# A change to a kernel

A Trainium2 kernel in Tile for eight cores. Each change is traced through the code before it is run; then its result is given, and at the end why.

## The inputs

From the reference program:

~~~python
kernel_name = 'mk_macaron_d1_jaxref_r8_9f22a4'
_drawn_inputs = setup_float32
def setup_float32(seed: int=0):
    np.random.seed(seed)
    _w = jnp.asarray
    def _L0_attn_setup():
        import jax, jax.numpy as jnp
        import numpy as np
        N_HEAD = 32
        ROPE_BASE = 10000.0
        def _rope_cos_sin(T, n_elem, dtype):
            theta = 1.0 / ROPE_BASE ** (jnp.arange(0, n_elem, 2, dtype=dtype) / n_elem)
            seq_idx = jnp.arange(T, dtype=dtype)
            idx_theta = jnp.outer(seq_idx, theta)
            idx_theta2 = jnp.concatenate([idx_theta, idx_theta], axis=-1)
            return (jnp.cos(idx_theta2), jnp.sin(idx_theta2))
        def _apply_rope(x, cos, sin):
            d2 = x.shape[-1] // 2
            rot = jnp.concatenate([-x[..., d2:], x[..., :d2]], axis=-1)
            return x * cos + rot * sin
        key = jax.random.key(0)
        k1, k2, k3, k4 = jax.random.split(key, 4)
        B, T, C = (1, 256, 512)
        s_in = 1.0 / np.sqrt(C)
        return {'x': jax.random.normal(k1, (B, T, C), jnp.float32), 'w_attn': jax.random.normal(k2, (3 * C, C), jnp.float32) * s_in, 'w_proj': jax.random.normal(k3, (C, C), jnp.float32) * s_in, 'adapter_wte': jax.random.normal(k4, (10, C), jnp.float32), 'gating': jnp.ones((1,), jnp.float32)}
    _L0_attn_in = _L0_attn_setup()
    def _L0_ffn_setup():
        import jax, jax.numpy as jnp
        import numpy as np
        HIDDEN = 512
        INTER = 1376
        def _ternary_quantize(w):
            scale = jnp.mean(jnp.abs(w))
            return jnp.clip(jnp.round(w / scale), -1.0, 1.0) * scale
        key = jax.random.key(0)
        kx, kg, ku, kd = jax.random.split(key, 4)
        x = jax.random.normal(kx, (2, 256, HIDDEN), dtype=jnp.float32)
        w_gate = _ternary_quantize(jax.random.normal(kg, (INTER, HIDDEN), dtype=jnp.float32) * 0.02)
        w_up = _ternary_quantize(jax.random.normal(ku, (INTER, HIDDEN), dtype=jnp.float32) * 0.02)
        w_down = _ternary_quantize(jax.random.normal(kd, (HIDDEN, INTER), dtype=jnp.float32) * 0.02)
        return {'x': x, 'w_gate': w_gate, 'w_up': w_up, 'w_down': w_down}
    _L0_ffn_in = _L0_ffn_setup()
    _d = {'L0_attn_x': _L0_attn_in['x'], 'L0_attn_w_attn': _L0_attn_in['w_attn'], 'L0_attn_w_proj': _L0_attn_in['w_proj'], 'L0_attn_adapter_wte': _L0_attn_in['adapter_wte'], 'L0_attn_gating': _L0_attn_in['gating'], 'L0_ffn_w_gate': _L0_ffn_in['w_gate'], 'L0_ffn_w_up': _L0_ffn_in['w_up'], 'L0_ffn_w_down': _L0_ffn_in['w_down']}
    _x0 = _d['L0_attn_x']
    _d['L0_attn_x'] = jax.random.normal(jax.random.fold_in(jax.random.key(0), 1), (4, 512, 512), dtype=_x0.dtype)
    del _x0
    return _d
def setup_float32(seed=0):
    import zlib
    import numpy as np
    out = dict(_drawn_inputs(seed))
    spreads = {}
    factors = {}
    for name, (base, spread) in spreads.items():
        noise = np.random.default_rng([zlib.crc32(name.encode()), seed]).standard_normal(out[name].shape)
        drawn = base * np.exp(spread * noise) if base else spread * noise
        out[name] = jnp.asarray(drawn.astype(out[name].dtype))
    for name, factor in factors.items():
        out[name] = (out[name] * factor).astype(out[name].dtype)
    return out
def setup_inputs():
    return {k: jnp.asarray(v).astype(jnp.bfloat16) for k, v in setup_float32(0).items()}
~~~

## The kernel

This version passes the check below.

~~~python
import numpy as np
import ml_dtypes
import concourse.bass as bass
import concourse.tile as tile
from concourse import mybir
from concourse.libnrt import (
    PhysicalAddress,
    get_dma_mask_from_physical,
    logical_to_physical_core_id,
)
BF = mybir.dt.bfloat16
F32 = mybir.dt.float32
I8 = mybir.dt.int8
ALU = mybir.AluOpType
AF = mybir.ActivationFunctionType
AX = mybir.AxisListType
LIMIT = 16.0 * 64.0**2
HF = 0.5 - 2.0**-17
I_TILES = [i * 128 for i in range(8)] + [992, 1120, 1248]
def input_shard_spec():
    return {"L0_attn_x": (("core_a", "core_b"), None, None)}
def _consts():
    ident = np.eye(128)
    r = np.arange(128)
    rot = r[:, None] == (r[None, :] ^ 8)
    mav = (r[:, None] // 16) == (r[None, :] // 16)
    tri = r[None, :] >= r[:, None]
    sel = np.zeros((128, 128))
    for a in range(10):
        sel[a, a::16] = 1
    par = np.stack([(r // 16) % 2 == 0, (r // 16) % 2 == 1], 1)
    ones = np.zeros((128, 2, 32))
    ones[:, 0, 0:16] = 1
    ones[:, 1, 16:32] = 1
    theta = 1.0 / 10000.0 ** (np.arange(0, 16, 2, dtype=np.float32) / np.float32(16))
    ang = np.outer(np.arange(512, dtype=np.float32), theta.astype(np.float32)).astype(np.float32)
    ang = np.concatenate([ang, ang], -1)
    cos, sin = np.cos(ang).T, np.sin(ang).T
    sgn = np.where(np.arange(16) < 8, -1.0, 1.0)[:, None]
    low = np.where(r[None, :] <= r[:, None], 3e38, -3e38)
    blk = r[:, None] // 16 == np.arange(32)[None, :]
    parts = [
        ident, rot, np.tile(cos, (8, 1)), np.tile(sin * sgn, (8, 1)), mav, tri, sel, par, ones.reshape(128, 64), low, blk
    ]
    names = ["ident", "rot", "cos", "sin", "mav", "tri", "sel", "par", "ones", "low", "blk"]
    offs, o = {}, 0
    for n, p in zip(names, parts):
        offs[n] = (o, o + p.shape[1])
        o += p.shape[1]
    return np.concatenate([p.astype(np.float32) for p in parts], 1).astype(ml_dtypes.bfloat16), offs
def kernel(tc, ins, outs):
    nc = tc.nc
    x, w_attn, w_proj = ins["L0_attn_x"], ins["L0_attn_w_attn"], ins["L0_attn_w_proj"]
    adapter, gating = ins["L0_attn_adapter_wte"], ins["L0_attn_gating"]
    w_gate, w_up, w_down = ins["L0_ffn_w_gate"], ins["L0_ffn_w_up"], ins["L0_ffn_w_down"]
    out = outs[0]
    cdata, coff = _consts()
    cdram = nc.inline_tensor(cdata, name="cdata")
    from contextlib import ExitStack
    with ExitStack() as es:
        P = es.enter_context(tc.sbuf_pool(name="persist", bufs=1))
        W = es.enter_context(tc.sbuf_pool(name="work", bufs=2))
        PR = es.enter_context(tc.sbuf_pool(name="probs", bufs=11))
        ordered = {
            mybir.EngineType.PE,
            mybir.EngineType.Activation,
            mybir.EngineType.DVE,
            mybir.EngineType.Pool,
            mybir.EngineType.SP,
        }
        pT = es.enter_context(tc.psum_pool(name="pT", bufs=2))
        pS = es.enter_context(tc.psum_pool(name="pS", bufs=2))
        pC = es.enter_context(tc.psum_pool(name="pC", bufs=2))
        def T(shape, dt=BF, name=None):
            return P.tile(shape, dt, name=name)
        xn_in = [T([128, 2, 4, 128], name=f"xn_in{p}") for p in range(2)]
        y_in = [T([128, 2, 2, 128], name=f"y_in{p}") for p in range(2)]
        every = [T([128, 8, 512], name=f"every{p}") for p in range(2)]
        part1 = ExitStack()
        part1.enter_context(tc.manual_schedule(engines=ordered))
        consts = T([128, cdata.shape[1]], name="consts")
        cid = coff["rot"][0]
        def C(n, rows=128):
            a, b = coff[n]
            return consts[0:rows, a:b]
        ident = C("ident")
        wrm = T([128, 512], name="wrm")
        nc.vector.memset(wrm[:], 0.0)
        neghalf = T([128, 1], F32, name="neghalf")
        nc.vector.memset(neghalf[:], -0.5)
        euler = T([128, 1], F32, name="euler")
        nc.vector.memset(euler[:], 2.718281828459045)
        onesf = T([128, 128], name="onesf")
        nc.vector.memset(onesf[:], 1.0)
        nhf = T([128, 1], F32, name="nhf")
        nc.vector.memset(nhf[:], -HF)
        dummy = T([1, 1], F32, name="dummy")
        ha = nc.scalar.partition_id() % 2
        xt = T([128, 2, 512], name="xt")
        for p in range(2):
            nc.scalar.dma_start(out=xt[:, p, :], in_=x[0, bass.ds(ha * 128 + p * 256, 128), :])
        nc.scalar.dma_start(out=consts[:, 0:cid], in_=cdram[:, 0:cid])
        nc.scalar.activation(out=dummy[:], in_=neghalf[0:1, :], func=AF.Silu)
        wgT = T([128, 4, 1376], name="wgT")
        wuT = T([128, 4, 1376], name="wuT")
        wdT = T([128, 11, 512], name="wdT")
        def load_gu(i0, i1):
            for w, t in ((w_gate, wgT), (w_up, wuT)):
                nc.sync.dma_start_transpose(out=t[:, :, i0:i1], in_=w[i0:i1, :])
        def load_d(a, n):
            i0 = I_TILES[a]
            nc.sync.dma_start_transpose(out=wdT[:, a : a + n, :], in_=w_down[:, i0 : i0 + n * 128])
        load_gu(0, 256)
        load_gu(256, 512)
        load_gu(512, 1024)
        load_d(0, 4)
        load_gu(1024, 1376)
        load_d(4, 4)
        load_d(8, 3)
        hs = nc.sync.partition_id() % 2
        waT = T([128, 3, 4, 256], name="waT")
        wvT = waT[:, 2]
        for w in (1, 0, 2):
            nc.sync.dma_start_transpose(out=waT[:, w], in_=w_attn[bass.ds(hs * 256 + w * 512, 256), :])
        nc.sync.dma_start(out=consts[:, cid:], in_=cdram[:, cid:])
        ad = T([10, 512], name="ad")
        nc.sync.dma_start(out=ad[:], in_=adapter[:, :])
        gt = T([128, 1], name="gt")
        nc.sync.dma_start(out=gt[:], in_=gating.rearrange("(a b) -> a b", a=1).broadcast_to([128, 1]))
        wp = T([128, 4, 512], name="wp")
        nc.sync.dma_start(out=wp[:], in_=w_proj.rearrange("(b p) c -> p b c", p=128))
        def layernorm_T(src, dst, src2=None):
            st = W.tile([128, 6], F32, name="st")
            mv = W.tile([128, 2], F32, name="mv")
            rs = W.tile([128, 1], F32, name="rs")
            xn = W.tile([128, 512], BF, name="xn")
            nc.vector.bn_stats(out=st[:], in_=src)
            nc.vector.bn_aggr(out=mv[:], in_=st[:])
            nc.vector.tensor_scalar(rs[:], mv[:, 1:2], 1e-5, None, op0=ALU.add)
            nc.gpsimd.tensor_tensor(out=rs[:], in0=rs[:], in1=neghalf[:], op=ALU.pow)
            yield
            nc.vector.tensor_scalar(xn[:], src if src2 is None else src2, mv[:, 0:1], rs[:], op0=ALU.subtract, op1=ALU.mult)
            ps = pT.tile([128, 4, 128], BF, name="ptx", tag="pT")
            for k in range(4):
                nc.tensor.transpose(ps[:, k, :], xn[:, k * 128 : k * 128 + 128], ident)
            yield
            nc.vector.tensor_copy(out=dst, in_=ps[:])
        def run(*gens):
            gens = list(gens)
            while gens:
                for g in list(gens):
                    if next(g, StopIteration) is StopIteration:
                        gens.remove(g)
        def ffn_mm(its, xnT, nt, pool, cols=None):
            ps = pool.tile([128, len(its), 2, nt], F32, name="gu", tag="pS" if pool is pS else "pT")
            for c in cols or (slice(0, nt),):
                for a, it in enumerate(its):
                    i0 = I_TILES[it]
                    for w, wt in enumerate((wgT, wuT)):
                        for k in range(4):
                            nc.tensor.matmul(
                                ps[:, a, w, c],
                                lhsT=wt[:, k, i0 : i0 + 128],
                                rhs=xnT(k, c),
                                start=k == 0,
                                stop=k == 3,
                            )
            return ps
        def ffn_act(ps, its, nt):
            q = len(its)
            shp = [128, q, nt]
            nm = f"{q * nt}"
            s = W.tile(shp, F32, name="silu", tag="silu" + nm)
            v = W.tile(shp, F32, name="vv", tag="vv" + nm)
            c = W.tile(shp, F32, name="clip", tag="clip" + nm)
            w8 = W.tile(shp, I8, name="w8", tag="w8" + nm)
            g, u = ps[:, :, 0, :], ps[:, :, 1, :]
            nc.scalar.activation(out=s[:], in_=g, func=AF.Silu, scale=1.0 / 128)
            nc.vector.tensor_tensor(out=v[:], in0=s[:], in1=u, op=ALU.mult)
            nc.vector.tensor_scalar(c[:], v[:], -HF, 0.0, op0=ALU.add, op1=ALU.max)
            nc.vector.scalar_tensor_tensor(out=w8[:], in0=v[:], scalar=HF, in1=c[:], op0=ALU.add, op1=ALU.min)
            return w8
        def ffn_body(groups, mm, nt, iq, down):
            w8s = []
            for i in range(len(groups) + 2):
                if i < len(groups):
                    w8s.append(ffn_act(mm(i), groups[i], nt))
                if 1 <= i <= len(groups):
                    its = groups[i - 1]
                    nc.scalar.mul(out=iq[:, its[0] : its[0] + len(its), :], in_=w8s[i - 1][:], mul=128.0)
                if i >= 2:
                    down(groups[i - 2])
                yield
        def ffn_out(ps, resid, dst, half=None, n=512):
            c = W.tile([128, n], F32, name="clip2", tag=f"clip2{n}")
            w8 = W.tile([128, n], I8, name="w82", tag=f"w82{n}")
            nc.scalar.activation(out=c[:], in_=ps, func=AF.Relu, bias=nhf[:], scale=1.0)
            nc.vector.scalar_tensor_tensor(out=w8[:], in0=ps, scalar=HF, in1=c[:], op0=ALU.add, op1=ALU.min)
            yield
            nc.vector.scalar_tensor_tensor(out=dst, in0=w8[:], scalar=0.5, in1=resid, op0=ALU.mult, op1=ALU.add)
            if half is not None:
                yield
                nc.scalar.mul(out=half, in_=w8[:], mul=0.5)
        IT_PAIRS = [[0, 1], [2, 3], [4, 5], [6, 7], [8, 9], [10]]
        warm = pS.tile([128, 512], F32, name="warm", tag="pS")
        for i in range(12):
            nc.tensor.matmul(warm[:], lhsT=wrm[:, 0:128], rhs=wrm[:], start=True, stop=True)
        xnT1 = T([128, 4, 2, 128], name="xnT1")
        run(*[layernorm_T(xt[:, p, :], xnT1[:, :, p, :]) for p in range(2)])
        nc.gpsimd.memset(every[0][:].bitcast(F32), 0.0)
        nc.gpsimd.memset(every[1][:].bitcast(F32), 0.0)
        vz = T([128, 4, 8, 96], name="vz")
        nc.gpsimd.memset(vz[:].bitcast(F32), 0.0)
        pa = [T([128, 32, 16], name=f"pa{p}") for p in range(2)]
        for p in range(2):
            nc.gpsimd.memset(pa[p][:].bitcast(F32), 0.0)
        nc.gpsimd.memset(wdT[0:32, 8, :], 0.0)
        iq1 = [T([128, 11, 128], name=f"iq1{t}") for t in range(2)]
        x1 = T([128, 2, 512], F32, name="x1")
        acc = [pC.tile([128, 512], F32, name=f"down{t}", tag="pC") for t in range(2)]
        w8s, pools = {}, [0]
        def M(t, i):
            pools[0] += 1
            pool = pS if pools[0] % 2 else pT
            w8s[t, i] = ffn_mm(IT_PAIRS[i], lambda k, c: xnT1[:, k, t, c], 128, pool)
        def A(t, i):
            w8s[t, i] = ffn_act(w8s[t, i], IT_PAIRS[i], 128)
        def U(t, i):
            M(t, i)
            A(t, i)
        def V(t, i):
            its = IT_PAIRS[i]
            nc.scalar.mul(out=iq1[t][:, its[0] : its[0] + len(its), :], in_=w8s.pop((t, i))[:], mul=128.0)
        def D(t, *pairs):
            for i in pairs:
                for it in IT_PAIRS[i]:
                    nc.tensor.matmul(
                        acc[t][:], lhsT=iq1[t][:, it, :], rhs=wdT[:, it, :], start=it == 0, stop=it == 10
                    )
        U(0, 0), U(0, 1), V(0, 0), U(1, 0), V(0, 1), U(1, 1), V(1, 0), U(0, 2), V(1, 1), U(0, 3), V(0, 2)
        D(0, 0, 1), U(1, 2), V(0, 3), U(0, 4), V(1, 2), U(0, 5), V(0, 4), U(1, 3), V(0, 5)
        D(0, 2, 3), U(1, 4), V(1, 3), D(0, 4, 5)
        def me(arm):
            lg = arm.logical
            base = lg - lg % 8
            phys = lambda r: logical_to_physical_core_id(base + r, arm.node_id_4, trn_type="TRN2")
            return lg % 8, phys
        def masks(ps, pds):
            taken, res = 0, []
            per = 16 // len(pds)
            for pd in pds:
                free = get_dma_mask_from_physical(ps, pd) & ~taken
                mine = [e for e in range(16) if free >> e & 1][:per]
                assert len(mine) == per, (ps, pd, free)
                m = sum(1 << e for e in mine)
                taken |= m
                res.append(m)
            return res
        def transfer(src, dst, pd, mask, sem):
            pa = PhysicalAddress.from_phys(pd)
            return bass.RemoteDMATransfer(
                dma_engine_mask=mask,
                srcs=[src],
                dsts=[bass.Dst(dst, rid=pa.rid, pnc=pa.pnc, write_sem=sem)],
            )
        def pair_send(parts, sem, acquire):
            for arm in tc.SwitchCoreId([mybir.EngineType.Pool], n=128):
                rank, phys = me(arm)
                h = rank % 2
                ps = phys(rank)
                members = [rank - h, rank - h + 1]
                ms = masks(ps, [phys(m) for m in members])
                trs = []
                for dh, (m, mask) in enumerate(zip(members, ms)):
                    src, dst = parts(h, dh)
                    trs.append(transfer(src, dst, phys(m), mask, sem.sem))
                cc.remote_dma_fused(trs)
            cc.wait_inc(sem, 16, acquire=[acquire])
        xnT2 = [T([128, 4, 128], name=f"xnT2{p}") for p in range(2)]
        wpT = T([128, 4, 512], name="wpT")
        def wp_T():
            for k2 in range(2):
                ps = pT.tile([128, 2, 4, 128], BF, name="ptw", tag="pT")
                for k in range(2):
                    for b in range(4):
                        kk = 2 * k2 + k
                        nc.tensor.transpose(ps[:, k, b, :], wp[:, b, kk * 128 : kk * 128 + 128], ident)
                nc.scalar.copy(out=wpT[:, 2 * k2 : 2 * k2 + 2, :], in_=ps[:].rearrange("p k b o -> p k (b o)"))
                yield
        def send_xn(p):
            pair_send(lambda h, dh: (xnT2[p][:], xn_in[p][:, h]), cc.sems[p], xn_in[p][:])
        half1 = T([128, 2, 512], name="half1")
        out0, out1 = (ffn_out(acc[p][:], xt[:, p, :], x1[:, p, :], half1[:, p, :] if p else None) for p in range(2))
        ln0, ln1 = (layernorm_T(x1[:, p, :], xnT2[p][:]) for p in range(2))
        adT = T([128, 4, 10], name="adT")
        akb = T([128, 2, 8, 16], name="akb")
        av = T([10, 256], name="av")
        avb = T([128, 2, 128], name="avb")
        def adapter_kv():
            ps = pT.tile([128, 4, 16], BF, name="ptad", tag="pT")
            for kc in range(4):
                nc.tensor.transpose(ps[:, kc, 0:10], ad[:, kc * 128 : kc * 128 + 128], ident[0:10, 0:10])
            nc.vector.tensor_copy(out=adT[:], in_=ps[:, :, 0:10])
            yield
            psk = pT.tile([128, 2, 10], F32, name="psk", tag="pT")
            for c in range(2):
                for kc in range(4):
                    nc.tensor.matmul(
                        psk[:, c, :],
                        lhsT=waT[:, 1, kc, c * 128 : c * 128 + 128],
                        rhs=adT[:, kc, :],
                        start=kc == 0,
                        stop=kc == 3,
                    )
            nc.vector.memset(akb[:], 0.0)
            for c in range(2):
                nc.vector.tensor_tensor(
                    out=akb[:, c, :, 0:10],
                    in0=psk[:, c, :].unsqueeze(1).broadcast_to([128, 8, 10]),
                    in1=C("mav").rearrange("p (h a) -> p h a", h=8)[:, :, 0:10],
                    op=ALU.mult,
                )
            yield
            psv = pT.tile([128, 256], F32, name="psv", tag="pT")
            for kc in range(4):
                nc.tensor.matmul(psv[0:10], lhsT=adT[:, kc, :], rhs=wvT[:, kc], start=kc == 0, stop=kc == 3)
            nc.vector.tensor_scalar(av[:], psv[0:10], gt[0:10], None, op0=ALU.mult)
            yield
            psv2 = pT.tile([128, 2, 128], F32, name="psv2", tag="pT")
            nc.tensor.matmul(psv2[:], lhsT=C("sel", 10), rhs=av[:], start=True, stop=True)
            nc.vector.tensor_tensor(
                out=avb[:], in0=psv2[:], in1=C("mav").unsqueeze(1).broadcast_to([128, 2, 128]), op=ALU.mult
            )
            yield
        q8 = T([128, 2, 512], name="q8")
        kz = T([128, 2, 2, 512], name="kz")
        parf = T([128, 2], F32, name="parf")
        sqs = T([128, 2, 2, 512], name="sqs")
        ones = C("ones").rearrange("p (a b) -> p a b", a=2)
        tri = C("tri")
        yT = [T([128, 2, 2, 128], name=f"yT{p}") for p in range(2)]
        paT = [T([128, 2, 256], name=f"paT{p}") for p in range(2)]
        def vproj(p):
            xi = xn_in[p]
            for b in range(2):
                ps = pT.tile([128, 8, 2, 16], F32, name="psv_", tag="pT")
                for kc in range(4):
                    nc.tensor.matmul(ps[:], lhsT=xi[:, b, kc, :], rhs=wvT[:, kc], start=kc == 0, stop=kc == 3)
                dst = vz[:, 2 * p + b].rearrange("p a (e y) -> p a e y", e=2)
                (nc.vector.tensor_copy if p else nc.scalar.copy)(out=dst[:, :, :, 0:16], in_=ps[:])
                yield
        def qk(p, w):
            xi = xn_in[p]
            tok = slice(p * 256, p * 256 + 256)
            ps = pT.tile([128, 2, 256], F32, name="psqk", tag="pT")
            for c in range(2):
                for kc in range(4):
                    nc.tensor.matmul(
                        ps[:, c, :],
                        lhsT=waT[:, w, kc, c * 128 : c * 128 + 128],
                        rhs=xi[:, :, kc, :],
                        start=kc == 0,
                        stop=kc == 3,
                    )
            raw = W.tile([128, 2, 256], BF, name="raw")
            nc.scalar.copy(out=raw[:], in_=ps[:])
            if p:
                nc.gpsimd.tensor_tensor(out=sqs[:, 1 - w, :, tok], in0=raw[:], in1=raw[:], op=ALU.mult)
            else:
                nc.scalar.activation(out=sqs[:, 1 - w, :, tok], in_=raw[:], func=AF.Square)
            yield
            ps2 = pT.tile([128, 2, 256], F32, name="psrot", tag="pT")
            nc.tensor.matmul(ps2[:], lhsT=C("rot"), rhs=raw[:], start=True, stop=True)
            t1 = W.tile([128, 2, 256], BF, name="t1")
            t2 = W.tile([128, 2, 256], BF, name="t2")
            cos, sin = (C(n)[:, tok].unsqueeze(1).broadcast_to([128, 2, 256]) for n in ("cos", "sin"))
            (nc.gpsimd if p or not w else nc.vector).tensor_tensor(out=t1[:], in0=raw[:], in1=cos, op=ALU.mult)
            nc.vector.tensor_tensor(out=t2[:], in0=ps2[:], in1=sin, op=ALU.mult)
            if w == 0:
                nc.vector.tensor_tensor(out=q8[:, :, tok], in0=t1[:], in1=t2[:], op=ALU.add)
            else:
                nc.vector.tensor_tensor(out=t1[:], in0=t1[:], in1=t2[:], op=ALU.add)
                nc.vector.tensor_scalar(kz[:, :, 0, tok], t1[:], C("par")[:, 0:1], None, op0=ALU.mult)
                if p:
                    nc.vector.tensor_scalar(kz[:, :, 1, tok], t1[:], C("par")[:, 1:2], None, op0=ALU.mult)
                else:
                    nc.scalar.activation(out=kz[:, :, 1, tok], in_=t1[:], func=AF.Copy, scale=parf[:, 1:2])
            yield
        def adapter_attn(p):
            ps = pT.tile([128, 2, 16, 16], F32, name="psas", tag="pT")
            for b in range(2):
                for c in range(2):
                    nc.tensor.matmul(
                        ps[:, b, 8 * c : 8 * c + 8, :],
                        lhsT=q8[:, c, (2 * p + b) * 128 : (2 * p + b + 1) * 128],
                        rhs=akb[:, c],
                        start=True,
                        stop=True,
                    )
            s = ps[:].rearrange("p b h a -> p (b h) a")[:, :, 0:10]
            mx = W.tile([128, 32], F32, name="amx")
            e = W.tile([128, 32, 10], F32, name="aexp")
            nc.vector.tensor_reduce(out=mx[:], in_=s, axis=AX.X, op=ALU.max)
            nc.vector.tensor_tensor(
                out=e[:], in0=s, in1=mx[:].unsqueeze(2).broadcast_to([128, 32, 10]), op=ALU.subtract
            )
            yield
            nc.scalar.activation(out=e[:], in_=e[:], func=AF.Exp, scale=512.0**-0.5)
            sm = W.tile([128, 32], F32, name="asum")
            yield
            nc.vector.tensor_reduce(out=sm[:], in_=e[:], axis=AX.X, op=ALU.add)
            nc.vector.reciprocal(out=sm[:], in_=sm[:])
            nc.vector.tensor_tensor(
                out=pa[p][:, :, 0:10], in0=e[:], in1=sm[:].unsqueeze(2).broadcast_to([128, 32, 10]), op=ALU.mult
            )
            yield
            pst = pT.tile([128, 2, 2, 128], BF, name="ptpa", tag="pT")
            for b in range(2):
                for c in range(2):
                    nc.tensor.transpose(
                        pst[:, c, b, :],
                        pa[p][:, b * 16 + c * 8 : b * 16 + c * 8 + 8, :].rearrange("p h a -> p (h a)"),
                        ident,
                    )
            nc.vector.tensor_copy(out=paT[p][:], in_=pst[:].rearrange("p c b q -> p c (b q)"))
            yield
        ssm = T([64, 2, 2], F32, name="ssm")
        flag = T([1, 1], mybir.dt.int32, name="flag")
        esc = T([128, 2], F32, name="esc")
        guard = {}
        def bounds(p):
            ps = pT.tile([64, 2, 256], F32, name="ssq", tag="pT")
            for w in range(2):
                for c in range(2):
                    nc.tensor.matmul(
                        ps[32 * c : 32 * c + 32, w, :],
                        lhsT=C("blk"),
                        rhs=sqs[:, w, c, p * 256 : p * 256 + 256],
                        start=True,
                        stop=True,
                        tile_position=(0, 32 * c),
                    )
            nc.vector.tensor_reduce(out=ssm[:, p, :], in_=ps[:], axis=AX.X, op=ALU.max)
        def decide(p):
            b2 = W.tile([64, 2], F32, name="b2")
            ok = W.tile([64, 1], BF, name="ok")
            if p:
                nc.vector.tensor_tensor(out=b2[:], in0=ssm[:, 0, :], in1=ssm[:, 1, :], op=ALU.max)
            bb = b2 if p else ssm[:, 0, :]
            nc.vector.tensor_scalar(ok[:], bb[:, 0:1], bb[:, 1:2], LIMIT, op0=ALU.mult, op1=ALU.is_le)
            ps = pT.tile([128, 1], F32, name="cnt", tag="pT")
            nc.tensor.matmul(ps[:], lhsT=onesf[0:64, :], rhs=ok[:], start=True, stop=True)
            nc.vector.tensor_scalar(esc[:, p : p + 1], ps[:], 63.5, 0.25, op0=ALU.is_gt, op1=ALU.mult)
            if p:
                nc.vector.tensor_scalar(flag[:], ps[0:1], 63.5, None, op0=ALU.is_lt)
        def load_flag():
            guard["rv"] = nc.values_load(
                flag[:],
                engines=(mybir.EngineType.Pool, mybir.EngineType.PE, mybir.EngineType.DVE),
                min_val=0,
                max_val=1,
                skip_runtime_bounds_check_because="a comparison",
            )
        def exact(p):
            with tc.If(guard["rv"] > 0):
                for b in range(2):
                    for c in range(2):
                        nk = (2 * p + b + 1) * 128
                        q0 = (2 * p + b) * 128
                        acc = pC.tile([128, 128], F32, name="accx", tag="pC")
                        for hd in range(8):
                            m, hi = hd // 2, hd % 2
                            rows = slice(32 * m, 32 * m + 32)
                            ps = pS.tile([128, 512], F32, name="sx", tag="pS")
                            nc.tensor.matmul(
                                ps[:, 0:nk],
                                lhsT=q8[rows, c, q0 : q0 + 128],
                                rhs=kz[rows, c, hi, 0:nk],
                                start=True,
                                stop=True,
                                tile_position=(32 * m, 0),
                            )
                            nc.vector.tensor_tensor(
                                out=ps[:, nk - 128 : nk], in0=ps[:, nk - 128 : nk], in1=C("low"), op=ALU.min
                            )
                            mx = W.tile([128, 1], F32, name="mxx")
                            z = W.tile([128, 1], F32, name="zx")
                            ex = W.tile([128, 512], F32, name="ex", tag="clip2512")
                            pr = W.tile([128, 512], BF, name="prx", tag="xn")
                            nc.vector.tensor_reduce(out=mx[:], in_=ps[:, 0:nk], axis=AX.X, op=ALU.max)
                            nc.vector.tensor_scalar(
                                ex[:, 0:nk], ps[:, 0:nk], mx[:], 0.25, op0=ALU.subtract, op1=ALU.mult
                            )
                            nc.gpsimd.tensor_tensor(
                                out=ex[:, 0:nk], in0=euler[:].broadcast_to([128, nk]), in1=ex[:, 0:nk], op=ALU.pow
                            )
                            nc.vector.tensor_reduce(out=z[:], in_=ex[:, 0:nk], axis=AX.X, op=ALU.add)
                            nc.vector.reciprocal(out=z[:], in_=z[:])
                            nc.vector.tensor_scalar(pr[:, 0:nk], ex[:, 0:nk], z[:], None, op0=ALU.mult)
                            pt = pT.tile([128, 4, 128], BF, name="ptxx", tag="pT")
                            for kb in range(nk // 128):
                                nc.tensor.transpose(pt[:, kb, :], pr[:, kb * 128 : kb * 128 + 128], ident)
                            prT = W.tile([128, 4, 128], BF, name="prT", tag="raw")
                            nc.vector.tensor_copy(out=prT[:, 0 : nk // 128], in_=pt[:, 0 : nk // 128])
                            for kb in range(nk // 128):
                                nc.tensor.matmul(
                                    acc[32 * m : 32 * m + 32, :],
                                    lhsT=vz[:, kb, 4 * c + m, 32 * hi : 32 * hi + 32],
                                    rhs=prT[:, kb, :],
                                    start=hi == 0 and kb == 0,
                                    stop=hi == 1 and kb == nk // 128 - 1,
                                    tile_position=(0, 32 * m),
                                    skip_group_check=True,
                                )
                        ax = W.tile([128, 128], F32, name="ax")
                        nc.vector.tensor_copy(out=ax[:], in_=acc[:])
                        ya = pT.tile([128, 128], F32, name="yax", tag="pT")
                        nc.tensor.matmul(
                            ya[:], lhsT=avb[:, c, :], rhs=paT[p][:, c, b * 128 : b * 128 + 128], start=True, stop=True
                        )
                        nc.vector.tensor_tensor(out=yT[p][:, b, c, :], in0=ax[:], in1=ya[:], op=ALU.add)
        def scores(p, c, u, un):
            e = u % 2
            tot = un[-1][3] + un[-1][2]
            ps = pS.tile([128, 2, 512], F32, name="sc", tag="pS")
            for kb, qs, n, off in un:
                for hi in range(2):
                    m = 2 * (u // 2) + hi
                    rows = slice(32 * m, 32 * m + 32)
                    nc.tensor.matmul(
                        ps[:, hi, off : off + n],
                        lhsT=kz[rows, c, e, kb * 128 : kb * 128 + 128],
                        rhs=q8[rows, c, 256 * p + qs : 256 * p + qs + n],
                        start=True,
                        stop=True,
                        tile_position=(32 * m, 0),
                    )
            pr = PR.tile([128, 2, 512], BF, name="pr")
            nc.scalar.activation(out=pr[:, :, 0:tot], in_=ps[:, :, 0:tot], func=AF.Exp, scale=esc[:, p : p + 1])
            if un[0][0] == 2 * p:
                d = pr[:].rearrange("p h (b x) -> p h b x", x=256)[:, :, :, 0:128]
                nc.vector.tensor_tensor(
                    out=d, in0=d, in1=tri.unsqueeze(1).unsqueeze(1).broadcast_to([128, 2, 2, 128]), op=ALU.mult
                )
            return pr
        def nosync(after, before):
            tc.add_manual_dep(
                after.ins,
                before.ins.name,
                mybir.DependencyInfo(mybir.DependencyClass.NoSync, mybir.DependencyReason.DATA),
                reason="accumulation start",
            )
        firsts = {}
        def pv(p, c, un, prs, nz):
            nkb = 2 * p + 2
            for kb, qs, n, off in un:
                for hi in range(2):
                    for z in range(2):
                        for m in range(4):
                            mm = nc.tensor.matmul(
                                nz[32 * m : 32 * m + 32, z, qs : qs + n],
                                lhsT=ones[:, hi, :] if z else vz[:, kb, 4 * c + m, 32 * hi : 32 * hi + 32],
                                rhs=prs[2 * (m // 2) + hi][:, m % 2, off : off + n],
                                start=kb == 0 and hi == 0 and z == 0,
                                stop=kb == nkb - 1 and hi == 1,
                                tile_position=(0, 32 * m),
                                skip_group_check=True,
                            )
                            if kb == 0 and hi == 0 and z == 0:
                                firsts[p, c, m] = mm
                            else:
                                nosync(mm, firsts[p, c, m])
        def norm(p, c, nz):
            ya = pT.tile([128, 256], F32, name="ya", tag="pT")
            nc.tensor.matmul(ya[:], lhsT=avb[:, c, :], rhs=paT[p][:, c, :], start=True, stop=True)
            rz = W.tile([128, 256], F32, name="rz")
            nc.scalar.activation(out=rz[:], in_=nz[:, 1, :], func=AF.Ln)
            last = nc.scalar.activation(out=rz[:], in_=rz[:], func=AF.Exp, scale=-1.0)
            nc.vector.tensor_tensor(out=rz[:], in0=nz[:, 0, :], in1=rz[:], op=ALU.mult)
            nc.vector.tensor_tensor(
                out=yT[p][:, :, c, :],
                in0=rz[:].rearrange("p (b q) -> p b q", b=2),
                in1=ya[:].rearrange("p (b q) -> p b q", b=2),
                op=ALU.add,
            )
            return last
        SHAPES = [
            [[(0, 0, 256, 0), (1, 128, 128, 256)]],
            [[(0, 0, 256, 0), (1, 0, 256, 256)], [(2, 0, 256, 0), (3, 128, 128, 256)]],
        ]
        batches = [(p, c, un) for p in range(2) for c in range(2) for un in SHAPES[p]]
        nzs = {}
        def attention(plan):
            def flush(late):
                (p, c, un), prs = late
                if un is SHAPES[p][0]:
                    nzs[p, c] = pC.tile([128, 2, 256], F32, name="nz", tag="pC")
                pv(p, c, un, prs, nzs[p, c])
            late = None
            for b, (p, c, un) in enumerate(batches):
                prs = []
                for m in range(4):
                    prs.append(scores(p, c, m, un))
                    if m == 1 and late:
                        flush(late)
                    for f in plan.pop((b, m), ()):
                        f()
                late = (p, c, un), prs
            flush(late)
            assert not plan, plan
        def send_y(p):
            pair_send(lambda h, dh: (yT[p][:, dh], y_in[p][:, h]), cc.sems[2 + p], y_in[p][:])
        x2 = T([128, 2, 512], F32, name="x2")
        fin = T([128, 2, 512], name="fin")
        xnT3 = [T([128, 4, 128], name=f"xnT3{p}") for p in range(2)]
        def proj(p, pj, start):
            for kc in range(4):
                nc.tensor.matmul(
                    pj[:],
                    lhsT=y_in[p][:, kc // 2, kc % 2, :],
                    rhs=wpT[:, kc, :],
                    start=start and kc == 0,
                    stop=kc == 3,
                )
        def proj_ln0():
            pj = pT.tile([128, 512], F32, name="pj", tag="pT")
            proj(0, pj, True)
            nc.vector.tensor_tensor(out=x2[:, 0, :], in0=pj[:], in1=x1[:, 0, :], op=ALU.add)
            yield from layernorm_T(x2[:, 0, :], xnT3[0][:])
        def proj_ln1():
            pj = pC.tile([128, 512], F32, name="pj", tag="pC")
            nc.tensor.matmul(pj[:], lhsT=ident, rhs=xt[:, 1, :], start=True, stop=False)
            nc.tensor.matmul(pj[:], lhsT=ident, rhs=half1[:, 1, :], start=False, stop=False)
            yield
            proj(1, pj, False)
            nc.scalar.copy(out=x2[:, 1, :], in_=pj[:])
            yield from layernorm_T(pj[:], xnT3[1][:], x2[:, 1, :])
        def ffn2(p):
            iq2 = W.tile([128, 11, 128], BF, name="iq2")
            ac = pC.tile([128, 512], F32, name="dn2", tag="pC")
            def down(its):
                for it in its:
                    nc.tensor.matmul(ac[:], lhsT=iq2[:, it, :], rhs=wdT[:, it, :], start=it == 0, stop=it == 10)
            yield from ffn_body(
                IT_PAIRS,
                lambda i: ffn_mm(IT_PAIRS[i], lambda k, c: xnT3[p][:, k, c], 128, pT if i % 2 else pS),
                128,
                iq2,
                down,
            )
            yield from ffn_out(ac[:], x2[:, p, :], fin[:, p, :])
        def gather(p):
            for arm in tc.SwitchCoreId([mybir.EngineType.Pool], n=128):
                rank, phys = me(arm)
                if rank != 0:
                    ps, pd = phys(rank), phys(0)
                    cc.remote_dma_fused(
                        [transfer(fin[:, p, :], every[p][:, rank], pd, get_dma_mask_from_physical(ps, pd), cc.sems[4 + p].sem)]
                    )
                else:
                    n_eng = sum(bin(get_dma_mask_from_physical(phys(r), phys(0))).count("1") for r in range(1, 8))
                    cc.wait_inc(cc.sems[4 + p], n_eng, acquire=[every[p][:]])
            nc.sync.dma_start(out=out[0, 256 * p : 256 * p + 128, :], in_=fin[:, p, :])
            for r in range(1, 8):
                t0 = 256 * p + (r % 2) * 128
                nc.sync.dma_start(out=out[r // 2, t0 : t0 + 128, :], in_=every[p][:, r, :])
        def chain(*gs):
            for g in gs:
                yield from g
        akv, a0, a1 = adapter_kv(), adapter_attn(0), adapter_attn(1)
        q0, q1, k0, k1, v0, v1 = qk(0, 0), qk(1, 0), qk(0, 1), qk(1, 1), vproj(0), vproj(1)
        l0, l1 = proj_ln0(), proj_ln1()
        def st(*gs):
            return [lambda g=g: next(g, None) for g in gs]
        def bd(p):
            return [lambda: bounds(p), lambda: decide(p)]
        def dense(n):
            ps = pS.tile([128, 512], F32, name="warm", tag="pS")
            for _ in range(n):
                nc.tensor.matmul(ps[:], lhsT=wrm[:, 0:128], rhs=wrm[:], start=True, stop=True)
        wpt = wp_T()
        next(out0)
        M(1, 5)
        D(1, 0, 1)
        V(1, 4)
        run(out0)
        next(ln0)
        cc = es.enter_context(
            tc.collective(
                replica_groups=[list(range(8))],
                shared_outs=[t[:] for t in (*xn_in, *y_in, *every)],
                sems=6,
            )
        )
        A(1, 5)
        D(1, 2, 3)
        V(1, 5)
        nc.scalar.preload_act_table_set("natural_log_exp_and_others")
        dense(3)
        next(ln0)
        run(ln0)
        send_xn(0)
        D(1, 4, 5)
        next(out1)
        next(out1)
        next(ln1)
        run(wpt)
        dense(2)
        nc.vector.tensor_copy(out=parf[:], in_=C("par"))
        next(k0)
        next(ln1)
        run(ln1)
        send_xn(1)
        next(q0)
        for f in st(k0, v0, q0) + [lambda: bounds(0)] + st(k1, akv, v0) + [lambda: decide(0)] + st(q1, akv, k1, q1):
            f()
        for f in st(akv, akv, akv):
            f()
        run(out0)
        run(out1)
        part1.close()
        plan = {
            (0, 0): bd(1),
            (0, 1): st(v1),
            (0, 2): st(v1),
            (0, 3): st(a0),
            (1, 0): st(a0),
            (1, 1): st(a0),
            (1, 2): st(a0),
            (1, 3): [load_flag],
            (2, 0): [lambda: norm(0, 0, nzs[0, 0])],
            (2, 2): [lambda: norm(0, 1, nzs[0, 1])],
            (3, 0): [lambda: exact(0), lambda: send_y(0)],
            (3, 1): st(a1),
            (3, 2): st(a1),
            (3, 3): st(a1),
            (4, 0): st(a1),
            (4, 2): [lambda: norm(1, 0, nzs[1, 0])],
            (4, 3): st(l0),
            (5, 0): st(l0),
            (5, 2): st(l0),
        }
        attention(plan)
        last_exp = norm(1, 1, nzs[1, 1])
        for g in (akv, a0, a1, q0, q1, k0, k1, v0, v1, l0, wpt):
            assert next(g, None) is None
        es.enter_context(tc.issue_after(last_exp.ins))
        nc.scalar.preload_act_table(AF.Silu)
        f0, f1 = ffn2(0), ffn2(1)
        next(f0)
        exact(1)
        send_y(1)
        next(l1)
        next(f0)
        next(f0)
        next(l1)
        next(f0)
        next(l1)
        next(f0)
        next(f0)
        run(l1)
        run(f0)
        gather(0)
        run(f1)
        gather(1)
~~~

## The check

Each version is built for the chip and then run in the instruction-level simulator with its race detector on. The run must end, and the outputs must be finite and agree with the reference within bounds. A version can fail by a data race, a semaphore race, a deadlock, NaN or inf, wrong values, a read of memory that it has not written, or a refusal by the build. The simulator fills memory that was never written with NaN and refuses most reads of bytes that still belong to an earlier tile. Tile gives a tile its slot at its first write; tiles of one tag take their slots in the order in which the code first writes them, while other ready work may be reordered; a deadlock over slots is found when the kernel is built.

## Change 1, to the kernel above

~~~diff
--- before.py
+++ after.py
@@ -60,7 +60,7 @@
     with ExitStack() as es:
         P = es.enter_context(tc.sbuf_pool(name="persist", bufs=1))
         W = es.enter_context(tc.sbuf_pool(name="work", bufs=2))
-        PR = es.enter_context(tc.sbuf_pool(name="probs", bufs=11))
+        PR = es.enter_context(tc.sbuf_pool(name="probs", bufs=6))
         ordered = {
             mybir.EngineType.PE,
             mybir.EngineType.Activation,
@@ -519,29 +519,29 @@
                             ya[:], lhsT=avb[:, c, :], rhs=paT[p][:, c, b * 128 : b * 128 + 128], start=True, stop=True
                         )
                         nc.vector.tensor_tensor(out=yT[p][:, b, c, :], in0=ax[:], in1=ya[:], op=ALU.add)
-        def scores(p, c, u, un):
-            e = u % 2
-            tot = un[-1][3] + un[-1][2]
-            ps = pS.tile([128, 2, 512], F32, name="sc", tag="pS")
-            for kb, qs, n, off in un:
-                for hi in range(2):
-                    m = 2 * (u // 2) + hi
+        def scores(p, c, kb, es):
+            qs = 128 * (kb - 2 * p) if kb > 2 * p else 0
+            n = 256 - qs
+            ps = pS.tile([128, len(es), 4, n], F32, name="sc", tag="pS")
+            for x, e in enumerate(es):
+                for m in (0, 2, 1, 3):
                     rows = slice(32 * m, 32 * m + 32)
                     nc.tensor.matmul(
-                        ps[:, hi, off : off + n],
+                        ps[:, x, m, :],
                         lhsT=kz[rows, c, e, kb * 128 : kb * 128 + 128],
-                        rhs=q8[rows, c, 256 * p + qs : 256 * p + qs + n],
+                        rhs=q8[rows, c, 256 * p + qs : 256 * p + 256],
                         start=True,
                         stop=True,
                         tile_position=(32 * m, 0),
                     )
-            pr = PR.tile([128, 2, 512], BF, name="pr")
-            nc.scalar.activation(out=pr[:, :, 0:tot], in_=ps[:, :, 0:tot], func=AF.Exp, scale=esc[:, p : p + 1])
-            if un[0][0] == 2 * p:
-                d = pr[:].rearrange("p h (b x) -> p h b x", x=256)[:, :, :, 0:128]
-                nc.vector.tensor_tensor(
-                    out=d, in0=d, in1=tri.unsqueeze(1).unsqueeze(1).broadcast_to([128, 2, 2, 128]), op=ALU.mult
-                )
+            pr = PR.tile([128, len(es), 4, n], BF, name="pr")
+            nc.scalar.activation(out=pr[:], in_=ps[:], func=AF.Exp, scale=esc[:, p : p + 1])
+            if kb >= 2 * p:
+                for x in range(len(es)):
+                    d = pr[:, x, :, 0:128]
+                    nc.vector.tensor_tensor(
+                        out=d, in0=d, in1=tri.unsqueeze(1).broadcast_to([128, 4, 128]), op=ALU.mult
+                    )
             return pr
         def nosync(after, before):
             tc.add_manual_dep(
@@ -551,25 +551,26 @@
                 reason="accumulation start",
             )
         firsts = {}
-        def pv(p, c, un, prs, nz):
+        def pv(p, c, kb, es, pr, nz):
             nkb = 2 * p + 2
-            for kb, qs, n, off in un:
-                for hi in range(2):
-                    for z in range(2):
-                        for m in range(4):
-                            mm = nc.tensor.matmul(
-                                nz[32 * m : 32 * m + 32, z, qs : qs + n],
-                                lhsT=ones[:, hi, :] if z else vz[:, kb, 4 * c + m, 32 * hi : 32 * hi + 32],
-                                rhs=prs[2 * (m // 2) + hi][:, m % 2, off : off + n],
-                                start=kb == 0 and hi == 0 and z == 0,
-                                stop=kb == nkb - 1 and hi == 1,
-                                tile_position=(0, 32 * m),
-                                skip_group_check=True,
-                            )
-                            if kb == 0 and hi == 0 and z == 0:
-                                firsts[p, c, m] = mm
-                            else:
-                                nosync(mm, firsts[p, c, m])
+            qs = 128 * (kb - 2 * p) if kb > 2 * p else 0
+            for x, e in enumerate(es):
+                for z in range(2):
+                    first = kb == 0 and e == 0 and z == 0
+                    for m in range(4):
+                        mm = nc.tensor.matmul(
+                            nz[32 * m : 32 * m + 32, z, qs:256],
+                            lhsT=ones[:, e, :] if z else vz[:, kb, 4 * c + m, 32 * e : 32 * e + 32],
+                            rhs=pr[:, x, m, :],
+                            start=first,
+                            stop=kb == nkb - 1 and e == 1,
+                            tile_position=(0, 32 * m),
+                            skip_group_check=True,
+                        )
+                        if first:
+                            firsts[p, c, m] = mm
+                        else:
+                            nosync(mm, firsts[p, c, m])
         def norm(p, c, nz):
             ya = pT.tile([128, 256], F32, name="ya", tag="pT")
             nc.tensor.matmul(ya[:], lhsT=avb[:, c, :], rhs=paT[p][:, c, :], start=True, stop=True)
@@ -584,29 +585,29 @@
                 op=ALU.add,
             )
             return last
-        SHAPES = [
-            [[(0, 0, 256, 0), (1, 128, 128, 256)]],
-            [[(0, 0, 256, 0), (1, 0, 256, 256)], [(2, 0, 256, 0), (3, 128, 128, 256)]],
+        units = [
+            (p, c, kb, es)
+            for p in range(2)
+            for c in range(2)
+            for kb in range(2 * p + 2)
+            for es in ([[0, 1]] if kb == 2 * p + 1 else [[0], [1]])
         ]
-        batches = [(p, c, un) for p in range(2) for c in range(2) for un in SHAPES[p]]
         nzs = {}
         def attention(plan):
-            def flush(late):
-                (p, c, un), prs = late
-                if un is SHAPES[p][0]:
+            late = []
+            def flush():
+                (p, c, kb, es), pr = late.pop(0)
+                if (p, c) not in nzs:
                     nzs[p, c] = pC.tile([128, 2, 256], F32, name="nz", tag="pC")
-                pv(p, c, un, prs, nzs[p, c])
-            late = None
-            for b, (p, c, un) in enumerate(batches):
-                prs = []
-                for m in range(4):
-                    prs.append(scores(p, c, m, un))
-                    if m == 1 and late:
-                        flush(late)
-                    for f in plan.pop((b, m), ()):
-                        f()
-                late = (p, c, un), prs
-            flush(late)
+                pv(p, c, kb, es, pr, nzs[p, c])
+            for i, u in enumerate(units):
+                late.append((u, scores(*u)))
+                for f in plan.pop(i, ()):
+                    f()
+                if len(late) > 2:
+                    flush()
+            while late:
+                flush()
             assert not plan, plan
         def send_y(p):
             pair_send(lambda h, dh: (yT[p][:, dh], y_in[p][:, h]), cc.sems[2 + p], y_in[p][:])
@@ -708,37 +709,34 @@
         dense(2)
         nc.vector.tensor_copy(out=parf[:], in_=C("par"))
         next(k0)
+        next(q0)
+        next(k0)
         next(ln1)
         run(ln1)
         send_xn(1)
-        next(q0)
-        for f in st(k0, v0, q0) + [lambda: bounds(0)] + st(k1, akv, v0) + [lambda: decide(0)] + st(q1, akv, k1, q1):
+        for f in [lambda: next(q0, None), lambda: bounds(0)] + st(v0, v0) + [lambda: decide(0)] + st(k1, akv, q1):
             f()
-        for f in st(akv, akv, akv):
-            f()
-        run(out0)
-        run(out1)
         part1.close()
         plan = {
-            (0, 0): bd(1),
-            (0, 1): st(v1),
-            (0, 2): st(v1),
-            (0, 3): st(a0),
-            (1, 0): st(a0),
-            (1, 1): st(a0),
-            (1, 2): st(a0),
-            (1, 3): [load_flag],
-            (2, 0): [lambda: norm(0, 0, nzs[0, 0])],
-            (2, 2): [lambda: norm(0, 1, nzs[0, 1])],
-            (3, 0): [lambda: exact(0), lambda: send_y(0)],
-            (3, 1): st(a1),
-            (3, 2): st(a1),
-            (3, 3): st(a1),
-            (4, 0): st(a1),
-            (4, 2): [lambda: norm(1, 0, nzs[1, 0])],
-            (4, 3): st(l0),
-            (5, 0): st(l0),
-            (5, 2): st(l0),
+            0: st(akv),
+            1: st(k1, akv),
+            2: st(q1, akv),
+            3: bd(1) + st(akv),
+            4: st(v1, a0),
+            5: st(v1, a0),
+            6: st(a0) + [load_flag],
+            7: st(a0),
+            8: [lambda: norm(0, 0, nzs[0, 0])],
+            9: [lambda: norm(0, 1, nzs[0, 1])],
+            10: [lambda: exact(0), lambda: send_y(0)],
+            11: st(a1),
+            12: st(a1),
+            13: st(a1),
+            14: st(a1),
+            15: [lambda: norm(1, 0, nzs[1, 0])],
+            16: st(l0),
+            17: st(l0),
+            19: st(l0),
         }
         attention(plan)
         last_exp = norm(1, 1, nzs[1, 1])
~~~

### Trace

1. The diff in order.
 - `PR` pool: `bufs` 11 to 6, tag `pr`.
 - `scores`: one key block per unit, four row tiles `m` into one `ps` tile (tag `pS`); `pr` is shaped `[128, len(es), 4, n]`; the mask runs per `x`.
 - `pv`: same `nz` targets, with the loop over `e` and a single `pr`.
 - `SHAPES`/`batches` become `units`; `attention` keeps a `late` list.
 - Prologue: `q0` and the second `k0` step come earlier; `k1`, `q1` and `akv` steps move out; the three `akv` steps, `run(out0)` and `run(out1)` are removed.
 - `plan` is keyed by unit number.

2. Space of `pr` and `ps`. With `es=[0]`, n=256: 1·4·256 = 1024 elements, so 2048 bytes bf16 and 4096 bytes fp32, two banks. With `[0,1]`, n=128: 2·4·128 = 1024, the same. PSUM use is unchanged and SBUF use falls. The list `late` holds at most 3 entries, under 6 slots. This closes.

3. Does `es` shadow the ExitStack? It is a parameter in `scores` and `pv`, a comprehension variable in `units`, and a local of `flush`. The kernel's own `es` still reaches `es.enter_context(tc.issue_after(...))`. No clash.

4. Units by hand. p=0 has, per c, kb0 [0], kb0 [1], kb1 [0,1]: units 0-5. p=1 has, per c, kb 0, 1 and 2 twice and kb3 once: 7 each, units 6-12 and 13-19. For p=1, kb=1, `kb > 2 * p` is false, so qs=0 and n=256; for kb=3, qs=128 and n=128. The mask for kb=2p covers queries 0..127 of the 256, and for kb=2p+1 all 128. Causality holds.

5. `pv` start flags. `nz` is 2·256·4 = 2048 bytes, one bank. The first matmul per m (kb 0, e 0, z 0) has `start=True`, clearing the bank's bits in quadrant m. The z=1 matmul then overwrites, since its bits are clear, and later ones add. Each `nosync` edge holds them behind `firsts`, and the Trainium skill (PSUM) gives the same rule per bank and quadrant. This closes.

6. Row tiles into one bank. For n=256, m=0 and m=1 fill bank 0 of `ps`, m=2 and m=3 fill bank 1, in the order 0, 2, 1, 3. For n=128, x=0 puts all four m, each 512 bytes, into bank 0. The slices at `rows`, which start at partition 32·m as `tile_position=(32 * m, 0)` repeats, make these different row tiles with K=32, writing all 128 output partitions. Previously `ps[:, hi, ...]` gave each bank a single m. Can two of them be in flight together? The Trainium skill (PSUM) says that two TensorE writes from different row tiles into one bank and quadrant collide and that software must keep them apart. Tile leaves only queue order between two TensorE instructions. No line places a wait between them, so the hazard is real on the chip; whether the simulator reports it is not shown by the printed lines. It stays open.

7. Plan against its data.
 - `k1` second step at 1, `q1` at 2, `bd(1)` at 3: unit 6 first reads q8 and esc for p=1, and unit 10 (kb=2) first reads the kz columns of `k1`, all written by then. `bounds(1)` reads `sqs`, written in the first `k1` and `q1` steps of the prologue.
 - `akv`: one step in the prologue, steps at 0..3. `akb` is written at 0 and `avb` at 2, before `a0` at 4 and `norm(0, 0)` at 8. `a0` runs at 4, 5, 6, 7 and writes `paT[0]` at 7.
 - `v1` at 4 and 5; the first kb=2 flush is unit 10 at i=12.
 - `load_flag` at 6 follows `decide(1)` at 3; `exact(0)` is at 10.

8. `pC` slots. Unit 2 flushes at i=4 and unit 5 at i=7, so both p=0 accumulators are finished before the norms at 8 and 9. Unit 6 flushes at i=8 after `norm(0, 0)` in the same trip. Unit 12 flushes at i=14, before `norm(1, 0)` at 15. Unit 13 flushes at 15, after the readers of older tiles. No circular hold appears.

9. Early `k0`. The second `k0` step reads `parf`, written by the `tensor_copy` just above, and `raw`, written in the first step. Two `raw` slots hold k0 and q0. `decide(0)` follows `bounds(0)`, which follows both first steps. Fine.

10. Removed `run(out0)`. An earlier `run(out0)` remains after `V(1, 4)`, and `half` is None for it. The generator was already exhausted, so nothing is lost.

11. Removed `run(out1)`. `out1` is `ffn_out(..., half1[:, p, :] if p else None)` with p=1. The first `next(out1)` stops at the yield after `w8`. The second issues the `scalar_tensor_tensor` into `x1[:, 1, :]`, then meets `if half is not None: yield` and stops. The line after it, `nc.scalar.mul(out=half, in_=w8[:], mul=0.5)`, needs a third advance. Does another line supply one? The prologue still has exactly `next(out1)`, `next(out1)`; `plan` has no `out1`; the closing assertion loops over `akv, a0, a1, q0, q1, k0, k1, v0, v1, l0, wpt`, without `out1`. None advances it.

12. Who reads `half1`? `proj_ln1` runs `nc.tensor.matmul(pj[:], lhsT=ident, rhs=half1[:, 1, :], start=False, stop=False)`, issued at the first `next(l1)`. No other line writes `half1`; it is a `persist` tile whose only writer was that `mul`. The matmul therefore reads 512 bf16 columns on 128 partitions that nothing wrote, on every schedule. The tile never has a first write, hence no slot from one. If it were read anyway, the NaN fill would travel through `pj` to `x2[:, 1, :]` and the output.

13. Weighing. The unwritten `half1` read is certain and independent of timing, and the missing writer can be met when the kernel is built, before any simulated matmul. The row tiles sharing a bank come earlier in program time but depend on the simulator checking them. The forecast is a read of never-written memory, with the bank conflict second and NaN third.

Verdict before the run: it reads memory that it has not written, or goes out of bounds (chance of passing: 3 in 100).

### Result

The version deadlocked.

~~~text
concourse.bass_interp.DeadlockException: Deadlock detected!
Tile accx_1272 (needed by I-1271, BassTileConditionalBlock from kernel.py::465) is waiting for a slot of tag 'pC' of pool 'pC' (bufs=2); only 1 of that tag's slots is held (by nz_1232), but this control-flow block can't start until as many are free as its body uses.
If the tiles on a line above must be live at the same time, raise bufs= for their tag or give some of them another tag.
Core 0, ins I-1904, BassTileSwitchBlock from kernel.py::267 deadlocked waiting for instruction I-1737, InstTensorTensor from kernel.py::521 to complete in instruction I-1904
Core 0, ins I-1904, BassTileSwitchBlock from kernel.py::267 deadlocked waiting for instruction I-1903, InstTensorTensor from kernel.py::521 to complete in instruction I-1904
Core 0, ins I-2033, InstRemoteWaitInc from kernel.py::278 deadlocked waiting for instruction I-1929, InstRemoteDMAHostgenTriggerAnt from kernel.py::277 to start in instruction I-2033
Core 0, ins I-2033, InstRemoteWaitInc from kernel.py::278 deadlocked waiting for instruction I-1992, InstRemoteDMAHostgenTriggerAnt from kernel.py::277 to start in instruction I-2033
~~~

## Trying a fix

The block of `exact(0)`, whose `accx` is the waiting tile, starts only with both `pC` slots free; `nz_1232` holds one. At i=8 the `flush()` of unit 6 first writes the accumulator of (1, 0), and its last reader is `norm(1, 0)` at 15. That norm needs units 11 and 12, whose `sc` tiles follow the block's `sx` tiles on tag `pS`. The plan entry `10: [lambda: exact(0), ...]` closes this circle; before the change, the block came ahead of that first `pv`. A repair must put both p=0 norms and `exact(0)` ahead of unit 6's flush. Entry 8 does so: unit 5 flushed at 7, `paT[0]` is ready, and plan functions precede the flush. Step 11 is also right that `out1` lacks its third advance, leaving `half1` unwritten; the removed `run(out1)` must return.

~~~diff
--- before.py
+++ after.py
@@ -717,4 +717,5 @@
         for f in [lambda: next(q0, None), lambda: bounds(0)] + st(v0, v0) + [lambda: decide(0)] + st(k1, akv, q1):
             f()
+        run(out1)
         part1.close()
         plan = {
@@ -727,7 +728,10 @@
             6: st(a0) + [load_flag],
             7: st(a0),
-            8: [lambda: norm(0, 0, nzs[0, 0])],
-            9: [lambda: norm(0, 1, nzs[0, 1])],
-            10: [lambda: exact(0), lambda: send_y(0)],
+            8: [
+                lambda: norm(0, 0, nzs[0, 0]),
+                lambda: norm(0, 1, nzs[0, 1]),
+                lambda: exact(0),
+                lambda: send_y(0),
+            ],
             11: st(a1),
             12: st(a1),
~~~

With entry 8, both p=0 accumulators are released before the block and `nz` of (1, 0) is first written after it, so both `pC` slots can come free. Units 6 to 8 hold three of six `pr` slots. `exact(1)` still precedes the first `dn2` write. `run(out1)` writes `half1` before `proj_ln1`. The main remaining risk is the pairs of row tiles sharing a bank in `scores`, which the simulator may report; a smaller one is another slot circle. Chance of passing: 82 in 100.

The patched version failed with a data race.

~~~text
concourse.bass_interp.WorkerRaceCondition: Worker process crashed during simulation: 1 (exit code 1), 2 (exit code 1), 3 (exit code 1), 4 (exit code 1), 5 (exit code 1), 6 (exit code 1), 7 (exit code 1)
Worker 1 raised bass_rust.PsumBankConflict: PSUM bank conflict (core 0): PE WRITE(sc_993) and the earlier PE WRITE(sc_993) both use PSUM bank 4, partitions 0-31, and nothing orders them: the earlier instruction is PE instruction #548 and engine PE is only synchronized with PE instructions through #530. PSUM collision: two Tensor Engine matmuls from different row tiles (stationary operands at SBUF partitions 0 and 32, tiling mode 32x128) write the same PSUM bank quadrant (partitions 0-127 and 0-127) without ordering. The PE array runs different row tiles of one tiling mode concurrently; on trn2 [cut]
[cut]
~~~

### A second try, on top of the first

The first fault is gone: the slot circle no longer shows, and a bank conflict that it hid does. It is the one step 6 left open. Both writes go to `sc_993`, in PSUM bank 4, by matmuls whose stationary operands start at SBUF partitions 0 and 32, so m=0 and m=1; instruction #548 finds PE synchronized only through #530. The rest of the message is cut. In `scores`, `ps[:, x, m, :]` with n=256 gives each m 1024 bytes, so two row tiles share a 2 KiB bank; with n=128 four do. Queue order does not separate them. A repair can give each bank one row tile. One key block of a pair of m over both e fills exactly two banks; the last key block takes two `ps` tiles. Unit numbers and `pr` size stay.

~~~diff
--- before.py
+++ after.py
@@ -520,27 +520,33 @@
                         )
                         nc.vector.tensor_tensor(out=yT[p][:, b, c, :], in0=ax[:], in1=ya[:], op=ALU.add)
-        def scores(p, c, kb, es):
+        def scores(p, c, kb, ms):
             qs = 128 * (kb - 2 * p) if kb > 2 * p else 0
             n = 256 - qs
-            ps = pS.tile([128, len(es), 4, n], F32, name="sc", tag="pS")
-            for x, e in enumerate(es):
-                for m in (0, 2, 1, 3):
-                    rows = slice(32 * m, 32 * m + 32)
-                    nc.tensor.matmul(
-                        ps[:, x, m, :],
-                        lhsT=kz[rows, c, e, kb * 128 : kb * 128 + 128],
-                        rhs=q8[rows, c, 256 * p + qs : 256 * p + 256],
-                        start=True,
-                        stop=True,
-                        tile_position=(32 * m, 0),
-                    )
-            pr = PR.tile([128, len(es), 4, n], BF, name="pr")
-            nc.scalar.activation(out=pr[:], in_=ps[:], func=AF.Exp, scale=esc[:, p : p + 1])
+            pr = PR.tile([128, len(ms), 2 * n], BF, name="pr")
+            for x in range(0, len(ms), 2):
+                ps = pS.tile([128, 2, 512], F32, name="sc", tag="pS")
+                for e in range(2):
+                    for hi in range(2):
+                        m = ms[x + hi]
+                        rows = slice(32 * m, 32 * m + 32)
+                        nc.tensor.matmul(
+                            ps[:, hi, e * n : e * n + n],
+                            lhsT=kz[rows, c, e, kb * 128 : kb * 128 + 128],
+                            rhs=q8[rows, c, 256 * p + qs : 256 * p + 256],
+                            start=True,
+                            stop=True,
+                            tile_position=(32 * m, 0),
+                        )
+                nc.scalar.activation(
+                    out=pr[:, x : x + 2, :], in_=ps[:, :, 0 : 2 * n], func=AF.Exp, scale=esc[:, p : p + 1]
+                )
             if kb >= 2 * p:
-                for x in range(len(es)):
-                    d = pr[:, x, :, 0:128]
-                    nc.vector.tensor_tensor(
-                        out=d, in0=d, in1=tri.unsqueeze(1).broadcast_to([128, 4, 128]), op=ALU.mult
-                    )
+                d = pr[:].rearrange("p m (e x) -> p m e x", e=2)[:, :, :, 0:128]
+                nc.vector.tensor_tensor(
+                    out=d,
+                    in0=d,
+                    in1=tri.unsqueeze(1).unsqueeze(1).broadcast_to([128, len(ms), 2, 128]),
+                    op=ALU.mult,
+                )
             return pr
         def nosync(after, before):
@@ -552,15 +558,16 @@
             )
         firsts = {}
-        def pv(p, c, kb, es, pr, nz):
+        def pv(p, c, kb, ms, pr, nz):
             nkb = 2 * p + 2
             qs = 128 * (kb - 2 * p) if kb > 2 * p else 0
-            for x, e in enumerate(es):
+            n = 256 - qs
+            for e in range(2):
                 for z in range(2):
                     first = kb == 0 and e == 0 and z == 0
-                    for m in range(4):
+                    for x, m in enumerate(ms):
                         mm = nc.tensor.matmul(
                             nz[32 * m : 32 * m + 32, z, qs:256],
                             lhsT=ones[:, e, :] if z else vz[:, kb, 4 * c + m, 32 * e : 32 * e + 32],
-                            rhs=pr[:, x, m, :],
+                            rhs=pr[:, x, e * n : e * n + n],
                             start=first,
                             stop=kb == nkb - 1 and e == 1,
@@ -587,9 +594,9 @@
             return last
         units = [
-            (p, c, kb, es)
+            (p, c, kb, ms)
             for p in range(2)
             for c in range(2)
             for kb in range(2 * p + 2)
-            for es in ([[0, 1]] if kb == 2 * p + 1 else [[0], [1]])
+            for ms in ([[0, 1, 2, 3]] if kb == 2 * p + 1 else [[0, 1], [2, 3]])
         ]
         nzs = {}
@@ -597,8 +604,8 @@
             late = []
             def flush():
-                (p, c, kb, es), pr = late.pop(0)
+                (p, c, kb, ms), pr = late.pop(0)
                 if (p, c) not in nzs:
                     nzs[p, c] = pC.tile([128, 2, 256], F32, name="nz", tag="pC")
-                pv(p, c, kb, es, pr, nzs[p, c])
+                pv(p, c, kb, ms, pr, nzs[p, c])
             for i, u in enumerate(units):
                 late.append((u, scores(*u)))
~~~

Every bank of `ps` now takes matmuls of one m only, and a bank is reused after the activation has read it. `pr` still has 1024 bf16 columns and `ps` two banks. Each quadrant of `nz` keeps a single `start` at kb 0, e 0, z 0. The last key block takes both `pS` slots in turn, each freed by its own activation, so no circle follows. A slip in the new indexing, or a further hidden race, is what remains. Chance of passing: 80 in 100.

The patched version passed the check.

The pass confirms that the bank conflict is gone with one row tile per bank; the patched version was not run on a chip. The second try misread one number: #548 is the earlier of the two writes, and at the later one PE was synchronized only through #530. The first try's "must" was also too strong: by the slot count, `exact(0)` right behind `norm(1, 0)` at 15, ahead of the flush of unit 13, would find both `pC` slots free as well; that placing was not run. The patch cures the fault and keeps one key block per unit, but a full key block is no longer split into one `e` over four row tiles `m`: each of its units takes two row tiles over both `e`, still four heads. The last key block still takes all four row tiles over both `e` in one unit. A separate `ps` tile per m would serve too. The return of `run(out1)` was never tested alone.

## Why change 1 failed

The message of the first run gives the first rule: a control-flow block starts only when as many slots of a tag are free as its body uses, not counting those that its own tiles already hold. Before the change, `exact(0)` at (3, 0) preceded the flush at (3, 1) that creates `nz` of (1, 0), so both `pC` slots could be free.

The second run showed a second fault. As the Trainium skill (PSUM) has it, different row tiles may not write one bank and quadrant at the same time, and software must keep them apart; queue order is not enough. Before the change, `m = 2 * (u // 2) + hi` with `ps[:, hi, off : off + n]` gave each bank of a tile a single m. Between two tiles in one slot, the wait for the `activation` that reads the first keeps the writes apart. This hazard is real on a chip too, once a program exists.

On a chip. The build stops while the instructions are being ordered, so no program exists and nothing reaches a chip.

The trace in hindsight. Step 8 went wrong. It recorded "Unit 6 flushes at i=8" and ended "No circular hold appears", but counted only the `nz` tiles of `pC`. `exact(0)`, which step 7 itself put at 10, was never entered in that list, though its body prints `tag="pC"`. Placing it between i=8 and `norm(1, 0)` at 15 would have shown one slot held and two wanted.

Step 6 found the second fault and rightly left the simulator's view open; the second run shows that its detector reports it, once the deadlock is gone. Steps 11 and 12 found a real gap, the missing third advance of `out1`, and the patched version has `run(out1)` back. Step 13's claim that the build could meet that gap first was not tested: the build stopped on the slots, and no later run lacked the line.

To carry over. When a change moves a conditional block or the first write of a tile relative to it, count for each tag the slots held by tiles live across the block, and compare the free ones with those its body uses. When it regroups matmuls, list the row tiles that write each PSUM bank, and where two different ones write one quadrant of it, look for a wait between them.
